# A change to a kernel

A Trainium2 kernel in raw Bass. Each change is traced through the code before it is run; then its result is given, and at the end why.

## The inputs

The reference program's inputs, by name, type and shape:

~~~text
x: float32 [6250, 256]
src: int32 [100000]
dst: int32 [100000]
L0_gnn_W0: float32 [256, 256]
L0_gnn_b0: float32 [256]
L0_gnn_g0: float32 [256]
L0_gnn_beta0: float32 [256]
L0_gnn_W1: float32 [256, 256]
L0_gnn_b1: float32 [256]
L0_gnn_g1: float32 [256]
L0_gnn_beta1: float32 [256]
L0_mix_w_qkv: float32 [768, 256, 5]
L0_mix_bn_gamma: float32 [768]
L0_mix_bn_beta: float32 [768]
L0_mix_w_dw: float32 [768, 1, 5]
L0_mix_w_pw: float32 [768, 32, 1]
L0_mix_w_res: float32 [256, 512, 1]
L0_mix_b_res: float32 [256]
L0_ffn_W_fx: float32 [256, 512]
L0_ffn_b_fx: float32 [512]
L0_ffn_W_x: float32 [256, 512]
L0_ffn_b_x: float32 [512]
L0_ffn_W_slice: float32 [64, 64]
L0_ffn_b_slice: float32 [64]
L0_ffn_W_q: float32 [64, 64]
L0_ffn_W_k: float32 [64, 64]
L0_ffn_W_v: float32 [64, 64]
L0_ffn_W_out: float32 [512, 256]
L0_ffn_b_out: float32 [256]
L0_ffn_temperature: float32 [1, 8, 1, 1]
~~~

## The kernel

This version passes the check below. Parts that the changes do not touch are left out, as marked.

~~~python
import concourse.bass as bass
from concourse import mybir
from contextlib import ExitStack
F32 = mybir.dt.float32
BF16 = mybir.dt.bfloat16
I32 = mybir.dt.int32
U16 = mybir.dt.uint16
ALU = mybir.AluOpType
ACT = mybir.ActivationFunctionType
AX = mybir.AxisListType
N, D = 6250, 256
P = 128
PT, NT = 125, 50
E = 100000
EQ = E // PT
NCK = 8
PADKEY = 480.0
GRP = 8
NGA = 784
NGRP = NGA // GRP
QS = 4
QS_LOG = 2
NSL = 992
NQ = NSL // QS
SUM_BANKS = ((3, 4, 5, 7), (6, 7))
QUADS_A_TILE = 5
SUMMED = 34
EQ_RING = 4
NSG = NSL // GRP
NPK = 3
# ... lines 31 to 36 stand in the diff
AHEAD = 2
XR = 4
SLOTS = 2 * (NM - 1) + 13
CH3 = 3 * D
NG = 16
H, HD, G = 8, 64, 64
HG = H * G
LN_EPS = 1e-5
MAXN = 0.9999899864196777
ATANH_MAXN = 6.102372169494629
PARTS = (slice(0, 112), slice(112, PT))
def rows_dma(eng, dst, src, sem):
    for p in PARTS:
        eng.dma_start(dst[p], src[p]).then_inc(sem, 16)
GRAM_TILES = dict(zip([(level, back) for level in range(8, 14) for back in range(2)],
                      ((0, 1), (1, 6), (6, 8), (8, 13), (13, 16), (16, 21), (21, 25), (25, 30), (30, 35), (35, 40), (40, 45), (45, 50))))
HIN = 6
# ... lines 54 to 58 left out
Y_TILES = dict(zip(Y_ENDS, zip([Y_FIRST] + list(Y_ENDS.values()), Y_ENDS.values())))
# ... lines 60 to 68 left out
assert sum(GROUPS) == NT
STAGES = ("W", "N", "M", "L", "D", "C", "Q", "V", "X", "Z", "R", "S", "B", "H", "T", "U", "O")
AFTER = {"O": "W", "T": "U", "H": "T", "B": "H", "X": "Z", "D": "C", "L": "D", "M": "L", "N": "M", "W": "N", "R": "S", "Q": "V"}
PE_COST = {"O": 1.2, "W": 1.6, "L": 2.1, "D": 0.6, "H": 1.6, "T": 0.6}
DVE_COST = {"N": 1.6, "M": 1.4, "X": 1.9, "Z": 1.0, "S": 1.3, "V": 1.3, "B": 0.45, "U": 0.5, "R": 0.2, "Q": 0.4}
# ... lines 74 to 80 left out
LATE_TICKS = {"U": (184, 191, 194, 199, 204, 209, 214, 219, 224, 229, 234, 239, 244, 247),
# ... lines 82 to 94 left out
              "N": (216, 220, 221, 225, 230, 232, 237, 241, 245, 245, 247, 249, 250, 253),
              "W": (220, 221, 224, 227, 231, 234, 239, 242, 247, 247, 248, 250, 251, 254),
              "O": (226, 227, 231, 232, 240)}
def second_layer_plan():
    starts = [sum(GROUPS[:g]) for g in range(len(GROUPS))]
    group_of = [g for g, n in enumerate(GROUPS) for _ in range(n)]
    at, nxt, plan = {}, {st: 0 for st in STAGES}, []
# ... lines 102 to 106 left out
    while nxt["O"] < NT:
# ... lines 108 to 110 left out
        for st in STAGES + tuple(CLOSE_STAGES if close else ""):
            while nxt[st] < counts[st]:
# ... lines 113 to 121 left out
                if any(at.get(one, tick + 1) > latest for one in need):
                    break
                if st in room and k >= room[st][0] and at.get((room[st][1], k - room[st][0]), tick) >= tick:
# ... lines 125 to 127 left out
                if st not in "SRVQ" and k and tick - at[st, k - 1] < (EVEN_PACE if tick < EVEN_UNTIL else 1):
# ... lines 129 to 132 left out
                at[st, k] = tick
# ... lines 134 to 154 left out
    for tick, items in late.items():
        left = sorted(items, key=lambda item: (first_tile(item), ORDER_IN_TICK.index(item[0])))
        while left:
            item = next(item for item in left if not any(one in left for one in needed(*item)))
            left.remove(item)
            plan[tick].append(item)
    return plan[:max(late) + 3], at, starts
PLAN, AT, GROUP_START = second_layer_plan()
FLAT = [item for items in PLAN for item in items]
LOGITS_AHEAD = {k: sum(st == "L" for st, _ in FLAT[:FLAT.index(("O", k))]) for k in range(TURNS_FROM)}
TURNS_AHEAD = {k: sum(st == "O" for st, _ in FLAT[:FLAT.index(("L", k))]) for k in range(NT)}
BANK_READS = {item: n + 1 for n, item in enumerate([i for i in FLAT if i[0] in "THD"])}
FIRST_GROUPS = [10, 10, 10, 10, 5, 3, 1, 1]
FIRST_START = [sum(FIRST_GROUPS[:g]) for g in range(len(FIRST_GROUPS))]
ROOTS = {item: n + 1 + 1 + len(FIRST_GROUPS) for n, item in enumerate([i for i in FLAT if i[0] in "SV"])}
def moved_at(tick):
    before = lambda n, lo, hi: PLAN[tick - n] if lo <= tick - n < min(hi, len(PLAN)) else []
# ... lines 172 to 178 left out
Z_FROM, Z_EACH = 112, 5
def scaled_halves():
    at, half = [], Z_FROM
    for g, n in enumerate(FIRST_GROUPS):
        half = max(half, VAR_HALF[g] + 2)
        for _ in range(n):
            if at[-Z_EACH:] == [half] * Z_EACH:
                half += 1
            at.append(half)
    return at
# ... lines 189 to 191 left out
GROUP_OF = [g for g, n in enumerate(GROUPS) for _ in range(n)]
def group_tiles(g):
    return slice(GROUP_START[g], GROUP_START[g] + GROUPS[g])
class Order:
    def __init__(self, eng, sem):
        self.eng, self.sem, self.count = eng, sem, 0
    def link(self, ins):
        ins.then_inc(self.sem, 1)
        self.count += 1
        self.eng.wait_ge(self.sem, self.count)
# ... lines 202 to 210 left out
    def turn(self):
        self.eng.sem_clear(self.sem)
# ... lines 213 to 224 left out
def at_slot(i, k):
    t, odd = divmod(i - k, 2)
# ... lines 227 to 229 left out
def window(step, slot):
    for half in range(max(HALVES, SLOTS)):
        if half < HALVES:
            step(half)
        if half < SLOTS:
            slot(half)
def live(i, lag, n=NT):
    if isinstance(i, int):
        return i - lag if 0 <= i - lag < n else None
    return i - lag
def gps_kernel(nc, a, out):
    ctx = ExitStack()
    with ctx:
        def sb(name, shape, dt=F32):
            return ctx.enter_context(nc.sbuf_tensor(name, shape, dt))
        def sem(name):
            return ctx.enter_context(nc.semaphore(name))
        x_d = a["x"].rearrange("(p t) c -> p t c", t=NT)
        x2_d = nc.dram_tensor("x2_rows", (N, D), F32, kind="Internal").ap().rearrange("(p t) c -> p t c", t=NT)
        out_d = out.rearrange("(p t) c -> p t c", t=NT)
# ... lines 250 to 255 stand in the diff
        nodes = nodes_all[0:PT, :].rearrange("p (t c) -> p t c", c=D)
        big = whole[:, NT * 257:]
        ffw = whole[0:PT, 0:2 * NT * 257].rearrange("p (h t c) -> p t h c", h=2, c=257)[:, :, :, 0:D]
        turned = whole[:, 0:2 * NT * 257].rearrange("p (h t c) -> p t h c", h=2, c=257)[:, :, :, 0:2 * PT]
# ... lines 260 to 267 stand in the diff
        arena_b = sb("arena_b", [P, 16 * 257 + 2 * GRP * PT])
        def carve(arena, at, shape, dt=F32, parts=P):
            n = 1
            for s in shape:
                n *= s
            words = n if dt in (F32, I32) else (n + 1) // 2
            v = arena[0:parts, at:at + words]
            if dt != F32:
                v = v.bitcast(dt)
            if len(shape) == 2:
                v = v.rearrange("p (a b) -> p a b", b=shape[1])
            elif len(shape) == 3:
                v = v.rearrange("p (a b c) -> p a b c", b=shape[1], c=shape[2])
            return v, at + words
        keys, o = carve(arena_a, 0, [2, NCK * P])
        e_src, o = carve(arena_a, o, [EQ], I32, PT)
        code, o = carve(arena_a, o, [EQ], I32, PT)
        reach, _ = carve(arena_a, o - EQ, [NGRP], I32, NT)
        reach_f, _ = carve(arena_a, o - EQ + NGRP, [NGRP], F32, NT)
        idle_f, _ = carve(arena_a, o - EQ + 2 * NGRP, [NGRP], F32, NT)
        bins, o = carve(arena_a, 4750 - 7 * (NT + 1), [7, NT + 1])
        assert o <= 4750
        s_dst, o = carve(arena_a, 0, [NGA], I32)
        s_row, o = carve(arena_a, o, [NSL])
        assert o <= 2 * NCK * P - 2 * (NQ // PACK)
        slot_row, o = carve(arena_a, 2 * NCK * P, [NSL], I32, 1)
        need_row, o = carve(arena_a, o, [2, NQ], U16, 1)
        tile_row, o = carve(arena_a, o, [NQ], F32, 1)
        pack_row, _ = carve(arena_a, 2 * NCK * P - 2 * (NQ // PACK), [NQ // PACK], I32, 1)
# ... lines 297 to 302 stand in the diff
        pick, _ = carve(arena_b, 2 * NSL, [NPK, NSL])
        bin_f, _ = carve(arena_b, 2 * NSL, [EQ], F32, PT)
        counted, o = carve(arena_b, 2 * NSL + EQ, [EQ], F32, PT)
        bin_b, o = carve(arena_b, o, [EQ], BF16, PT)
        ident_b, o = carve(arena_b, o, [PT + 1], BF16, PT)
        ident_b = ident_b[:, 0:PT]
        sizes, o = carve(arena_b, o, [3, NT])
        assert o <= 5 * NSL
        eq_ring = [carve(arena_b, 2 * NSL + EQ + k * EQ // 2, [EQ], BF16, PT)[0] for k in range(2)]
        eq_ring += [carve(arena_a, NCK * P + k * EQ // 2, [EQ], BF16, PT)[0] for k in range(2)]
        wstage, _ = carve(arena_b, 5 * NSL, [2, 2, D])
        split_f, o = carve(arena_b, 5 * NSL, [(NCK - 1) * P])
        shift_col, o = carve(arena_b, o, [P], F32, NT)
        minus_p, o = carve(arena_b, o, [P], F32, NT)
        assert o <= 16 * 257 + 2 * GRP * PT
        split_i = keys.bitcast(I32)
        gam, o = carve(arena_b, 16 * 257 + 2 * GRP * PT - 2 * D, [D], F32, PT)
# ... lines 320 to 328 left out
        bins_i = sb("bins_i", [P, 2, NT + 1], I32)
        tile_cols = sb("tile_cols", [NT, 6])
        pair_end, last_step, first_less, tile_quads, idle_before = (tile_cols[:, k:k + 1] for k in (0, 2, 3, 4, 5))
        lane = sb("lane", [P, 1], I32)
        block_id = sb("block_id", [P, NCK], I32)
        sign = sb("sign", [P, 7])
        sign_b = sb("sign_b", [P, 3, NCK])
        flip = sb("flip", [P, 6])
        flip_b = sb("flip_b", [P, 4, NCK])
# ... lines 338 to 343 left out
        split, wa = carve(big, 0, [4, CH3], F32, 3)
        split_bf, wa = carve(big, wa, [3, CH3], BF16, 3)
        wqkv, wa = carve(big, wa, [2, CH3])
        wqkv_flat = big[:, wa - 2 * CH3:wa]
        wblock, wa = carve(big, wa, [6, P])
        wblock_flat = big[:, wa - 6 * P:wa]
        wres, wa = carve(big, wa, [4, D])
        wres_flat = big[:, wa - 4 * D:wa]
        bres, wa = carve(big, wa, [D], F32, PT)
        qbias3, wa = carve(big, wa, [CH3], BF16, 3)
        wres_stage, wa = carve(big, wa, [2, 2 * D])
        bn_gam, wa = carve(big, wa, [CH3])
        bn_bet, wa = carve(big, wa, [CH3])
        pw_stage, wa = carve(big, wa, [6, 32])
        pw_turned, wa = carve(big, wa, [6, 32])
        dw_stage, wa = carve(big, wa, [6, 5])
        assert wa <= NT * 257
        hin, _ = carve(big, NT * 257, [HIN, 257], F32, PT)
        y_ring, wa = carve(big, NT * 257 + HIN * 257, [Y_PARTS * Y_PART, D], F32, PT)
        yT_ring, wa = carve(big, wa, [4, PT])
        assert wa <= NT * 257 + 6 * 5 * D
        wq_stage, wa = carve(big, NT * 257, [6, 5 * D])
        prod, wa = carve(big, wa, [4, CH3])
        chunk_row, _ = carve(big, wa, [NSL], F32, 1)
        cov, wa = carve(big, wa, [2, D])
        mu, wa = carve(big, wa, [D])
        muT, wa = carve(big, wa, [2])
        offT, wa = carve(big, wa, [2])
        off_row, wa = carve(big, wa, [D], F32, 1)
        assert wa <= NT * 257 + NT * D
        e_tmp, wa = carve(big, NT * 257 + 6 * 5 * D, [2, EQ], I32, PT)
        less, _ = carve(big, wa, [NT, NT], BF16)
        upper, wa = carve(big, NT * 257 + 6 * 5 * D + 4 * CH3 + 2 * D + D + 4 + D, [NCK * P // 2])
        assert wa <= NT * 257 + NT * D
# ... lines 378 to 383 left out
        junk, o = carve(nodes_all, o, [2 * CH3], F32, PT)
        hin_w, o = carve(nodes_all, o, [2, D], F32, PT)
        ft, o = carve(nodes_all, o, [2, D], F32, PT)
        assert o <= NT * D
        wqkv_w, o = carve(arena_b, 2 * D + 4 * PT, [2, CH3])
        wqkv_w_flat = arena_b[:, o - 2 * CH3:o]
        wblock_w, o = carve(arena_b, o, [6, P])
        wblock_w_flat = arena_b[:, o - 6 * P:o]
        wres_w, o = carve(arena_b, o, [4, D])
        wres_w_flat = arena_b[:, o - 4 * D:o]
        bres_w, o = carve(arena_b, o, [D], F32, PT)
        qbias_w, o = carve(arena_b, o, [CH3], BF16, 3)
        b0_row, o = carve(arena_b, o, [D], F32, PT)
        assert o <= 16 * 257 + 2 * GRP * PT - 2 * D
        away_b, o = carve(arena_b, 0, [GRP, PT], BF16)
        u_two, o = carve(arena_b, o, [2, D], F32, PT)
# ... lines 400 to 413 stand in the diff
        wxT, o = carve(nodes_all, o, [4, D])
        lsplit, o = carve(nodes_all, o, [4, HG], F32, 3)
        lsplit_bf, o = carve(nodes_all, o, [3, HG], BF16, 3)
        lbrow, o = carve(nodes_all, o, [HG], F32, 3)
        bo_row, o = carve(nodes_all, o, [D], F32, 3)
        gb_row, o = carve(nodes_all, o, [D], F32, 3)
        turned_cols, o = carve(nodes_all, o, [P], F32, NT)
        assert o <= NT * D
        w_fx, o = carve(arena_a, 0, [2, HG])
        w_out, o = carve(arena_a, o, [H, D], F32, HD)
        b_fx, o = carve(arena_a, o, [HG], F32, 1)
        beta_row, o = carve(arena_a, o, [HG], F32, 1)
        assert o <= 4750
        m_out, _ = carve(arena_b, 16 * 257 + 2 * GRP * PT - 4 * D, [4, D])
        x2_all = mixo
        tok, o = carve(arena_b, 0, [4, 257])
# ... lines 430 to 437 left out
        assert o <= 16 * 257 + 2 * GRP * PT - 4 * D
# ... lines 439 to 447 left out
        few = sb("few", [PT, NT], I32)
# ... lines 449 to 452 left out
        order_row = sb("order_row", [1, NT], I32)
        ps = ctx.enter_context(nc.psum_tensor("ps", [P, 8, 512], F32))
        sems = {}
        def s(name):
            if name not in sems:
                sems[name] = sem(name)
            return sems[name]
        sort_buf = {}
        at = 1 + sum(range(1, 8))
        for level in range(8, 18):
            sort_buf[level] = ((at + 1) % 2, (at + 1 + level - 7) % 2)
            at += 1 + (level - 7) + 7
        def run_halves(v, width, gap):
            g = v[:, 0:width].rearrange("p (g c) -> p g c", c=2 * gap)
            return g[:, :, 0:gap], g[:, :, gap:2 * gap]
        def tile_numbers(engine):
            held = {}
            def tile_of(k):
                part = k // 16
                if part not in held:
                    held.clear()
                    _, held[part] = nc.values_load_multi_w_load_instructions(
                        order_row[0:1, part * 16:min(part * 16 + 16, NT)], [engine], min_val=0, max_val=NT - 1,
# ... lines 476 to 481 stand in the diff
        def first_rows_stored(engine):
            for g in range(NT // 10):
                engine.wait_ge(s(f"x1_stored{g}"), 160)
        def all_mix_stored(engine):
            engine.wait_ge(s("mix_tiles_done"), 1)
            for par in range(2):
                engine.wait_ge(s(f"mix_stored{par}"), 16 * parity_count(NM - 1 - (NM - 1 - par) % 2))
        block = ctx.enter_context(nc.Block())
        @block.sync
        def _(sp):
            sp.dma_start(e_src, a["src"].rearrange("(p c) -> p c", c=EQ)).then_inc(s("edges_loaded"), 16)
            sp.dma_start(code, a["dst"].rearrange("(p c) -> p c", c=EQ)).then_inc(s("edges_loaded"), 16)
            for k in range(5):
                rows_dma(sp, nodes[:, 10 * k:10 * k + 10, :], x_d[:, 10 * k:10 * k + 10, :], s(f"nodes_back{k}"))
            for l in range(2):
                sp.dma_start(wstage[:, l, :, :], a[f"L0_gnn_W{l}"].rearrange("(b p) d -> p b d", p=P)).then_inc(s("gw_loaded"), 16)
            sp.dma_start(wq_stage, a["L0_mix_w_qkv"].rearrange("(j p) c k -> p j (c k)", p=P)).then_inc(s("wq_loaded"), 16)
            mix = lambda name: a[f"L0_mix_{name}"]
            ffn = lambda name: a[f"L0_ffn_{name}"]
            for dst, src in ((wres_stage, mix("w_res").rearrange("(b p) c k -> p b (c k)", p=P)),
# ... lines 502 to 506 left out
                sp.dma_start(dst, src).then_inc(s("small_loaded"), 16)
            for dst, src in ((w_small[0:HD, 0, :], ffn("W_slice")),
                             (w_small[HD:P, 0, :], ffn("W_slice")),
                             (w_small[0:HD, 1, :], ffn("W_q")),
                             (w_small[0:HD, 2, :], ffn("W_k")),
                             (w_small[0:HD, 3, :], ffn("W_v")),
                             (b_x8[:, :], ffn("b_x").rearrange("(h c) -> h c", c=HD)),
                             (b_sl[:, :], ffn("b_slice").partition_broadcast(3)),
                             (inv_temp[:, :], ffn("temperature").rearrange("a h b c -> (a h b c)").partition_broadcast(P))):
                sp.dma_start(dst, src).then_inc(s("ffn_loaded"), 16)
            def store_xn(k):
                sp.wait_ge(s("xn_ready"), 10 * (k + 1))
                rows_dma(sp, xn_d[:, 10 * k:10 * k + 10, :], nodes[:, 10 * k:10 * k + 10, :], s("xn_stored"))
            def store_y(k):
                sp.wait_ge(s("xw_kept"), Y_PART * (k + 1))
                rows_dma(sp, table_d[0][:, Y_PART * k:Y_PART * (k + 1), :],
                         y_ring[:, Y_PART * (k % Y_PARTS):Y_PART * (k % Y_PARTS + 1), :], s(f"y_stored{k % Y_PARTS}"))
# ... lines 524 to 535 stand in the diff
                sp.dma_start(dst, a[src].partition_broadcast(PT)).then_inc(s("gamma_loaded"), 16)
            def free_slots(l, first):
                _, quads_before = nc.values_load_multi_w_load_instructions(
                    free_row[0:1, l, first:first + 16], [mybir.EngineType.SP], min_val=1, max_val=2 * NQ,
                    skip_runtime_bounds_check_because="a sum of clamped counts, held to one or more by a maximum before it is stored")
                return quads_before
            for first in range(0, NGRP - RG, 16):
                quads_before = free_slots(0, first)
                for grp in range(first, min(first + 16, NGRP - RG)):
# ... lines 545 to 550 stand in the diff
            all_mix_stored(sp)
            sp.wait_ge(s("z_ready"), NT)
            sp.dma_start(gam, a["L0_gnn_g1"].partition_broadcast(PT)).then_inc(s("gamma_loaded"), 16)
            sp.dma_start(bet, a["L0_gnn_beta1"].partition_broadcast(PT)).then_inc(s("gamma_loaded"), 16)
            sp.dma_start(wx_stage, ffn("W_x").rearrange("(k p) n -> p k n", p=P)).then_inc(s("first_ffn_loaded"), 16)
# ... lines 556 to 561 stand in the diff
                for grp in range(first, min(first + 16, NGRP - RG)):
# ... lines 563 to 568 stand in the diff
            for dst, src in ((w_fx, ffn("W_fx").rearrange("(k p) n -> p k n", p=P)),
                             (w_out, ffn("W_out").rearrange("(h c) n -> c h n", c=HD)),
                             (b_fx, ffn("b_fx").rearrange("(o n) -> o n", o=1))):
                sp.dma_start(dst, src).then_inc(s("ffn_loaded"), 16)
            for par in range(2):
                sp.wait_ge(s(f"x2_stored{par}"), 16 * (NT // 2))
            for k in range(5):
                rows_dma(sp, x2_all[:, 10 * k:10 * k + 10, :], x2_d[:, 10 * k:10 * k + 10, :], s(f"nodes_back{k}"))
            tile_of = tile_numbers(mybir.EngineType.SP)
            for k in range(NT):
                tile = tile_of(k)
                sp.wait_ge(s("out_ready"), k + 1)
                for p in PARTS:
                    sp.dma_start(out_d[p, tile, :], x2_all[p, k, :].unsqueeze(1)).then_inc(s("out_stored"), 16)
            sp.wait_ge(s("out_stored"), 32 * NT)
            sp.wait_ge(s("xn_stored"), 160)
            y_all_stored(sp)
            first_rows_stored(sp)
        @block.gpsimd
        def _(pool):
# ... lines 589 to 594 left out
            po.link(pool.memset(ident[:, :], 0.0))
            po.link(pool.affine_select(out=ident[:, :], in_=ident[:, :], compare_op=ALU.not_equal, fill=1.0, base=0,
                                       pattern=[[-1, P]], channel_multiplier=1))
            po.link(pool.iota(iota_row[:, :], [[1, PT]], **iota))
            po.link(pool.iota(tcmp, [[1, NSL]], **iota))
            po.link(pool.memset(minus_p, -float(P)))
            po.link(pool.memset(counts[:, 0:1], 0.0))
            po.link(pool.iota(lane[:, :], [[0, 1]], base=0, channel_multiplier=1))
            po.link(pool.iota(block_id[:, :], [[1, NCK]], base=0, channel_multiplier=0))
            po.link(pool.iota(place[:, 0:(NSL // P) * P], [[0, NSL // P], [1, P]], base=0, channel_multiplier=-1, allow_small_or_imprecise_dtypes=True))
            po.link(pool.iota(place[:, (NSL // P) * P:NSL], [[1, NSL % P]], base=0, channel_multiplier=-1, allow_small_or_imprecise_dtypes=True))
            pool.sem_inc(s("consts_set"), 1)
            pool.wait_ge(s("prods_ready"), 1)
            po.link(pool.iota(chunk_row, [[1, NSL]], base=1, channel_multiplier=0, allow_small_or_imprecise_dtypes=True))
            pool.sem_inc(s("consts_set"), 1)
            def gather_group(l, grp):
# ... lines 611 to 617 stand in the diff
                        bass.IndirectOffsetOnAxis(ap=s_dst[:, n:n + 1], axis=0)).then_inc(s(f"gathered{slot}"), 16)
            for l in range(2):
                if l == 0:
                    pool.wait_ge(s("dst_ready"), 1)
                    pool.wait_ge(s("ring_free"), 1)
                    y_all_stored(pool)
                else:
                    pool.wait_ge(s("ring_free"), 2)
                    first_rows_stored(pool)
                for grp in range(NGRP):
                    gather_group(l, grp)
        @block.scalar
        def _(act):
            ao = Order(act, s("act_order"))
            act.wait_ge(s("bins_ready"), 1)
            act.wait_ge(s("consts_set"), 1)
# ... lines 634 to 652 left out
            def normalize(first, stop):
                for t in range(first, stop):
# ... lines 655 to 667 left out
            def keep_tiles(level, back):
                if (level, back) in Y_TILES:
                    first, stop = Y_TILES[level, back]
                    turned, made = y_banks(level, back)
                    for t in range(first, stop + 1):
                        if t < stop:
                            keep_turned(t, turned)
                        if t > first:
# ... lines 676 to 686 left out
            for level in range(8, 18):
                gap = 1 << (level - 8)
                blocks = NCK - 1 if level <= 14 else NCK
# ... lines 690 to 710 left out
                if level == 13:
                    act.wait_ge(s("stats_made"), STATS["gram"])
                    act.activation(offT.unsqueeze(2), ps[:, 6:8, D:257], ACT.Copy, scale=1.0 / N).then_inc(s("off_ready"), 1)
                    act.activation(cov, ps[:, 6:8, 0:D], ACT.Copy, scale=1.0 / N).then_inc(s("cov_ready"), 1)
# ... lines 715 to 720 left out
            act.activation(split_f, split_i[:, 1, 0:(NCK - 1) * P], ACT.Copy).then_inc(s("halves_ready"), 1)
# ... lines 722 to 726 left out
            for l in range(2):
                def first_half(grp):
                    for k in range(GRP // 2):
                        act.activation(away_b[:, k, :], iota_row[:, :], ACT.Abs, bias=s_row[:, grp * GRP + k:grp * GRP + k + 1])
                def onehots(grp, rest=False, l=l):
                    made = (grp - RG + 1) * (GRP // QS) + NQ * l
# ... lines 733 to 735 left out
                    for k in range(GRP // 2 if rest else 0, GRP):
                        ins = act.activation(far[:, k, :], iota_row[:, :], ACT.Abs, bias=s_row[:, grp * GRP + k:grp * GRP + k + 1])
                    ao.link(ins)
                    ao.link(act.activation(onehot[:, GRP * (grp % RG):GRP * (grp % RG + 1), :], far, ACT.Relu, scale=-1.0, bias=ones[:, 0:1]))
# ... lines 740 to 810 left out
                act.wait_ge(s("rows_ready"), 2)
                act.wait_ge(s("ring_free"), l + 1)
                if l == 0:
                    y_all_stored(act)
                    act.wait_ge(s("xn_stored"), 160)
                y_tile, store_tile = tile_numbers(mybir.EngineType.Activation), tile_numbers(mybir.EngineType.Activation)
# ... lines 817 to 854 left out
                x1_tile, base_tile = tile_numbers(mybir.EngineType.Activation), tile_numbers(mybir.EngineType.Activation)
# ... lines 856 to 877 left out
                def second_step(st, k):
# ... lines 879 to 891 left out
                    if st == "Z":
# ... lines 893 to 895 left out
                        act.activation(th_ring[:, k % 2, :], acc[:, k, 0:D], ACT.Tanh).then_inc(s("tanh_done"), 1)
# ... lines 897 to 902 left out
                    if st == "D":
# ... lines 904 to 906 left out
                        act.activation(xlT_ring, ps[:, 5, 0:2 * PT].rearrange("p (k c) -> p k c", k=2), ACT.Copy).then_inc(s("bank5_read"), 1)
# ... lines 908 to 913 left out
                if l == 0:
                    load_rows(0)
                    load_rows(1)
                    for grp in range(AHEAD):
                        onehots(grp)
# ... lines 919 to 928 left out
                else:
                    factor_root()
                    for grp in range(AHEAD):
                        onehots(grp)
                    first_rows_stored(act)
# ... lines 934 to 947 left out
                    assert all(st not in "UX" for items in PLAN[-2:] for st, k in items)
# ... lines 949 to 980 left out
        def _(pe):
# ... lines 982 to 1006 left out
            for n in range(12):
                k, j = divmod(n, 6)
# ... lines 1009 to 1012 left out
            for n in range(8):
                k, b = divmod(n, 2)
# ... lines 1015 to 1020 left out
            def keep_busy(bank, n, width=4 * P):
                for _ in range(n):
# ... lines 1023 to 1037 left out
            def y_tiles(first, stop, turned, made):
                for t in range(first, stop + 1):
                    if t < stop:
                        turn_tile(t, turned)
                    if t > first:
# ... lines 1043 to 1091 left out
            for level in range(8, 18):
                blocks = NCK - 1 if level <= 14 else NCK
# ... lines 1094 to 1111 left out
                if level == 17:
                    blocks = NCK - 1
                    pe.matmul(ps[0:1, 3, 3 * P:3 * P + NGRP], ones[0:NT, 0:1], reach_f, start=True, stop=True)
# ... lines 1115 to 1146 left out
            pe.wait_ge(s("halves_ready"), 1)
            for j in range((NSL + P - 1) // P):
                ns = slice(j * P, min(j * P + P, NSL))
                at = ps[:, 4 + j // 4, j % 4 * P:j % 4 * P + ns.stop - ns.start]
                back = [k for k in range(NPK) if 0 <= j - k < NCK - 1]
                pe.matmul(at, minus_p, tcmp[:, ns], start=True, stop=False)
                for k in back:
                    mm = pe.matmul(at, split_f[:, (j - k) * P:(j - k + 1) * P], pick[:, k, ns], start=False, stop=(k == back[-1]))
            mm.then_inc(s("pairs_made"), 1)
            pe.wait_ge(s("weights_moved"), 5)
            pe.wait_ge(s("rows_ready"), 2)
            for l in range(2):
                pe.wait_ge(s("agg_added_credit"), l + 1)
                loaded = {}
                def products(half):
                    for q in (2 * half, 2 * half + 1):
# ... lines 1163 to 1170 stand in the diff
                    loaded["slots"], loaded["needs"] = slots, needs
                def quad_of(at, l=l):
                    r, k = divmod(at, ROUND // QS)
                    if k == 0:
                        load_numbers(r)
                    slots, needs = loaded["slots"], loaded["needs"]
                    q, banks, width = at + NQ * l, SUM_BANKS[l], 257 - l
                    if k * QS % GRP == 0:
                        pe.wait_ge(s("onehot_ready"), 2 * r + k * QS // GRP + 1 + NSG * l)
                    pe.wait_ge(s("landed"), needs[k])
                    if at >= len(banks):
                        pe.wait_ge(s("agg_added"), q - len(banks) + 1)
                    for n in range(QS):
                        mm = pe.matmul(ps[0:PT, banks[at % len(banks)], 0:width], onehot[:, ROUND * (r % 2) + QS * k + n, :],
                                       gat[:, bass.ds(slots[QS * k + n], 1), 0:width].squeeze(), start=(n == 0), stop=(n == QS - 1))
# ... lines 1186 to 1252 left out
                def set_up(tick):
# ... lines 1254 to 1265 left out
                    if tick == 2:
                        pe.wait_ge(s("first_ffn_loaded"), 48)
                        for n in range(8):
                            j, k = divmod(n, 2)
# ... lines 1270 to 1281 left out
                def second_step(st, k):
# ... lines 1283 to 1303 left out
                    if st == "L":
# ... lines 1305 to 1310 left out
                        for n in range(2):
                            mm = pe.matmul(ps[0:PT, 4, :], xlT_ring[:, n, :], wc[:, n, :], start=False, stop=(n == 1))
# ... lines 1313 to 1399 left out
        def _(dve):
            do = Order(dve, s("dve_order"))
            link = do.link
            bit_i = bins_i[:, 0, 0:NCK]
            dve.wait_ge(s("consts_set"), 1)
            for j in range(7):
                link(dve.tensor_scalar(bins_i[:, 1, j:j + 1], lane[:, :], j, 1, ALU.arith_shift_right, ALU.bitwise_and))
            link(dve.tensor_scalar(sign[:, :], bins_i[:, 1, 0:7], 2.0, -1.0, ALU.mult, ALU.add))
            link(dve.tensor_tensor(flip[:, :], sign[:, 0:6], sign[:, 1:7], ALU.mult))
            for j in range(3):
                link(dve.tensor_scalar(bit_i, block_id[:, :], j, 1, ALU.arith_shift_right, ALU.bitwise_and))
# ... lines 1411 to 1417 left out
            link(dve.scalar_tensor_tensor(out=bin_f, in0=quot, scalar=-float(NT), in1=e_src, op0=ALU.mult, op1=ALU.add))
# ... lines 1419 to 1422 left out
            for t in range(SUMMED, NT):
                link(dve.tensor_scalar(eq_ring[2 + t % 2], bin_b, float(t), 0.0, ALU.is_lt, ALU.add, accum_out=counts[0:PT, t:t + 1]))
            do.mark(dve.memset(counts[0:PT, NT:NT + 1], float(EQ)))
            do.wait()
            dve.sem_inc(s("counts_ready"), 1)
            def take_ranks():
# ... lines 1429 to 1443 left out
                for t in range(NT):
                    if t >= EQ_RING:
                        dve.wait_ge(s("eq_used"), t - EQ_RING + 1)
                    dve.tensor_scalar(eq_ring[t % EQ_RING], bin_b, float(t), rank[0:PT, t:t + 1], ALU.is_equal, ALU.mult).then_inc(s("eq_made"), 1)
                    if t == EQ_RING:
# ... lines 1449 to 1452 left out
                        link(dve.tensor_scalar(perm[:, :], iota_row[0:NT, 0:NT], rank_cols[:, 1:2], None, ALU.is_equal))
# ... lines 1454 to 1458 left out
                link(dve.tensor_tensor(keys.bitcast(I32)[0:PT, 0, 0:EQ], bin_i, code, ALU.bitwise_or))
# ... lines 1460 to 1506 left out
            dve.tensor_scalar(c0, c2, float(D), 1e-30, ALU.mult, ALU.max).then_inc(s("norm2_ready"), 1)
# ... lines 1508 to 1532 left out
            width = (NCK - 1) * P
# ... lines 1534 to 1603 left out
            for level in range(8, 18):
                blocks = NCK - 1 if level <= 14 else NCK
# ... lines 1606 to 1615 left out
                assert cur == sort_buf[level][0]
# ... lines 1617 to 1629 left out
                assert cur == sort_buf[level][1]
                dve.sem_inc(s("columns_merged"), 1)
                if level == 15:
# ... lines 1633 to 1637 left out
                    do.mark(dve.tensor_scalar(ceil_i, quads_to, float(P - 1), None, ALU.add))
# ... lines 1639 to 1646 left out
                    do.mark(dve.tensor_scalar(ceil_i[:, T], quads[:, T], float(QS - 1), None, ALU.add))
                    do.mark(dve.tensor_tensor(held[:, 0:NT], floor_i[:, 0:NT], quads[:, T], ALU.add))
                    do.mark(dve.memset(held[:, NT:NT + 1], float(NGA)))
                    do.mark(dve.tensor_scalar(first7[:, T], floor_i[:, 0:NT], -float(GRP - 1), None, ALU.add))
# ... lines 1651 to 1655 left out
                    do.mark(dve.tensor_scalar(idle[:, T], bin_id[:, T], float(QUADS_A_TILE), None, ALU.mult))
                    do.mark(dve.memset(quads_to[:, NT:NT + 1], float(NQ)))
                    do.mark(dve.tensor_scalar(held, held, 1.0, None, ALU.max))
                    do.wait()
                    link(dve.tensor_tensor_scan(quads_to[:, NT - 1:0:-1], moved[:, NT:1:-1], idle[:, NT - 1:0:-1], float(NQ), ALU.add, ALU.min))
# ... lines 1661 to 1664 left out
                    link(dve.tensor_scalar(quads_to, quads_to, float(QS), None, ALU.mult))
# ... lines 1666 to 1669 left out
                if level == 16:
# ... lines 1671 to 1673 left out
                    link(dve.tensor_scalar(reach, iota_row[0:NT, 0:NGRP], float(GRP), first_less, ALU.mult, ALU.subtract))
# ... lines 1675 to 1696 left out
            link(dve.tensor_scalar(s_dst, keys.bitcast(I32)[:, 1, 0:NGA], 8191, None, ALU.bitwise_and))
            dve.sem_inc(s("dst_ready"), 1)
            y_all_stored(dve)
            link(dve.memset(gat[:, :, D:257], 1.0))
            dve.engine_nop().then_inc(s("ring_free"), 1)
            dve.wait_ge(s("tiles_made"), 1)
            halved = lambda ap: ap.rearrange("p (k c) -> p k c", k=2)
            do.mark(dve.tensor_scalar(tile_row, ps[0:1, 5, 0:NQ], float(NT - 1), None, ALU.min))
            do.mark(dve.tensor_tensor(halved(pick[:, 0, :]), ps[:, 6:8, 0:NSL // 2], halved(place), ALU.is_equal))
            dve.wait_ge(s("columns_turned"), 20)
            width = (NCK - 1) * P
            turned = ps[:, 2:4, :].rearrange("p a b -> p (a b)").bitcast(I32)[:, 0:width]
            dve.tensor_scalar(split_i[:, 1, 0:width], turned, 13, 8191, ALU.arith_shift_right, ALU.bitwise_and).then_inc(s("halves_split"), 1)
            for k in range(1, NPK):
                do.mark(dve.scalar_tensor_tensor(out=halved(pick[:, k, :]), in0=ps[:, 6:8, 0:NSL // 2], scalar=-float(k * P), in1=halved(place),
                                                 op0=ALU.add, op1=ALU.is_equal))
            do.wait()
            dve.sem_inc(s("picks_made"), 1)
            dve.wait_ge(s("tiles_made"), 2)
            dve.wait_ge(s("consts_set"), 2)
            link(dve.scalar_tensor_tensor(out=halved(chunk_row), in0=ps[0:1, 6:8, 0:NSL // 2], scalar=-1.0, in1=halved(chunk_row), op0=ALU.mult, op1=ALU.add))
            link(dve.scalar_tensor_tensor(out=halved(chunk_row), in0=ps[0:1, 0:2, 0:NSL // 2], scalar=bins[0:1, 5, 0:1], in1=halved(chunk_row), op0=ALU.add, op1=ALU.min))
            in_word = lambda ap, k: ap.rearrange("p (w c) -> p w c", c=PACK)[:, :, k]
            for k in (2, 1, 0):
                link(dve.scalar_tensor_tensor(out=in_word(tile_row, k), in0=in_word(tile_row, k + 1), scalar=64.0, in1=in_word(tile_row, k),
                                              op0=ALU.mult, op1=ALU.add))
            do.mark(dve.tensor_scalar(slot_row, chunk_row, -1.0, None, ALU.add))
            last_of_quad = chunk_row.rearrange("p (q c) -> p q c", c=QS)[:, :, QS - 1]
            for l in range(2):
# ... lines 1726 to 1732 stand in the diff
            link(dve.memset(acc[:, 32:NT, :], 0.0))
            dve.wait_ge(s("pairs_made"), 1)
            dve.wait_ge(s("halves_ready"), 1)
            link(dve.tensor_scalar(s_row, ps[:, 4:6, :].rearrange("p a b -> p (a b)")[:, 0:NSL], -1.0, None, ALU.mult))
            dve.sem_inc(s("rows_ready"), 1)
            def clear_rows(g):
                dve.wait_ge(s(f"x1_stored{g}"), 160)
                link(dve.memset(acc[:, 10 * g:10 * g + 10, :], 0.0))
            for l in range(2):
                if l == 0:
                    link(dve.memset(acc[:, 0:16, :], 0.0))
                    dve.wait_ge(s("weights_moved"), 5)
                    link(dve.memset(acc[:, 16:32, :], 0.0))
                else:
                    dve.engine_nop().then_inc(s("ring_free"), 1)
                    all_mix_stored(dve)
# ... lines 1749 to 1754 left out
                def addition(at, l=l):
                    if at % (16 * PACK) == 0:
                        _, loaded = nc.values_load_multi_w_load_instructions(
                            pack_row[0:1, at // PACK:min(at // PACK + 16, NQ // PACK)], [mybir.EngineType.DVE], min_val=0, max_val=64 ** PACK - 1,
                            skip_runtime_bounds_check_because="four tile numbers of six bits, each held to NT - 1 by a minimum")
                        words[:] = loaded
                    q, banks, width = at + NQ * l, SUM_BANKS[l], 257 - l
                    word = words[at // PACK % 16]
                    to = acc[:, bass.ds(((word >> (6 * (at % PACK))) & 63).with_bounds(min_val=0, max_val=NT - 1), 1), 0:width]
# ... lines 1764 to 1766 left out
                    dve.tensor_tensor(to, ps[0:PT, banks[at % len(banks)], 0:width].unsqueeze(1), to, ALU.add).then_inc(s("agg_added"), 1)
# ... lines 1768 to 1830 left out
                def add_bias(k):
                    if k == 0:
                        dve.wait_ge(s("gamma_loaded"), 48)
                    row = x1_ring[:, k % X1_RING, :]
                    dve.wait_ge(s(f"x1_row{k % X1_RING}"), 16 * (k // X1_RING + 1))
                    do.mark(dve.tensor_tensor(row, row, b0_row, ALU.add))
# ... lines 1837 to 1904 left out
                def second_step(st, k, tick):
                    row = acc[:, k, 0:D]
                    if st == "U":
# ... lines 1908 to 1911 left out
                        dve.scalar_tensor_tensor(out=u_two[:, k % 2, :], in0=row, scalar=rdeg[:, k:k + 1], in1=x1_ring[:, k % X1_RING, :],
                                                 op0=ALU.mult, op1=ALU.add).then_inc(s("u_ready"), 1)
                    if st == "B":
                        dve.wait_ge(s("bank5_read"), BANK_READS["H", k])
                        do.mark(dve.bn_stats(lnst[:, k, :], row))
# ... lines 1917 to 1929 left out
                    if st == "Z":
                        link(dve.scalar_tensor_tensor(out=row, in0=row, scalar=mean[:, k:k + 1], in1=gam, op0=ALU.subtract, op1=ALU.mult))
                        dve.scalar_tensor_tensor(out=row, in0=row, scalar=cols[:, 2, k:k + 1], in1=bet, op0=ALU.mult, op1=ALU.add).then_inc(s("z_ready"), 1)
                    if st == "X":
# ... lines 1934 to 1938 left out
                        do.mark(dve.scalar_tensor_tensor(out=row, in0=th_ring[:, k % 2, :], scalar=1.0, in1=row, op0=ALU.add, op1=ALU.mult))
                        do.wait()
                        dve.tensor_tensor(row, row, base, ALU.add).then_inc(s("x2_made"), 1)
                        dve.wait_ge(s("x2_made"), k + 1)
                        do.mark(dve.bn_stats(lnst[:, k, :], row))
# ... lines 1944 to 1952 left out
                    if st == "N":
# ... lines 1954 to 1997 left out
def kernel(**inputs):
# ... lines 1999 to 2004 left out
    for name, value in inputs.items():
        value = _np.ascontiguousarray(value)
        arrays[f"in_{name}_dram"] = value
        args[name] = nc.dram_tensor(f"in_{name}_dram", value.shape, _mybir.dt.from_np(value.dtype), kind="ExternalInput").ap()
    out = nc.dram_tensor("out_0_dram", (N, D), _mybir.dt.float32, kind="ExternalOutput").ap()
# ... lines 2010 to 2012 left out
~~~

## The check

Each version is built for the chip and then run in the instruction-level simulator with its race detector on. The run must end, and the outputs must be finite and agree with the reference within bounds. A version can fail by a data race, a semaphore race, a deadlock, NaN or inf, wrong values, a read of memory that it has not written, or a refusal by the build. The simulator fills memory that was never written with NaN and refuses most reads of bytes that still belong to an earlier tile. The race detector takes semaphore waits and drains, with what follows from them, as order. Queue order serves between TensorE's matmuls and transposes, except in the row-tile case below; on another engine it does not order a compute instruction's write after an earlier compute instruction's read, whatever the distance. It also counts as data races, when nothing orders them, two engines on one PSUM bank and 32-partition quadrant, reads included; two matmuls from different row tiles of one tiling mode into one bank and quadrant; and two Pool instructions in which different Q7 cores both read or both write the same 16 partitions, the cores being counted from each operand's start partition. A wait on an engine's compute instruction covers its earlier compute instructions. Most reads of SBUF or PSUM bytes last written under another tensor's name are refused, padding included.

## Change 1, to the kernel above

~~~diff
--- before.py
+++ after.py
@@ -31,6 +31,11 @@
 ROUND = 16
 PACK = 4
 RG = 4
+FED_EVERY = 64
+FED_CHUNKS = NGA // FED_EVERY
+FED_SLOT = RG * GRP
+FED_GROUPS = FED_EVERY // GRP
+FED_BATCH = 16
 UNR = 5
 NM = NT
 HALVES = 2 * NSL // ROUND
@@ -250,6 +255,7 @@
         table = [nc.dram_tensor(f"table{l}", (N, D), F32, kind="Internal").ap() for l in range(2)]
         table_d = [t.rearrange("(p t) c -> p t c", t=NT) for t in table]
         xn_d = nc.dram_tensor("xn_rows", (N, D), F32, kind="Internal").ap().rearrange("(p t) c -> p t c", t=NT)
+        fed_d = nc.dram_tensor("fed_numbers", (FED_CHUNKS, P), I32, kind="Internal").ap()
         mix_d = nc.dram_tensor("mix_rows", (N, D), F32, kind="Internal").ap().rearrange("(p t) c -> p t c", t=NT)
         whole = sb("whole", [P, 3 * NT * 257])
         nodes_all = whole[:, 0:NT * D]
@@ -260,8 +266,8 @@
         acc = big[0:PT, 0:NT * 257].rearrange("p (t c) -> p t c", c=257)
         mixo = big[0:PT, NT * 257:NT * 257 + NT * D].rearrange("p (t c) -> p t c", c=D)
         ring_at = NT * 257
-        gat = big[:, ring_at:ring_at + RG * GRP * 257].rearrange("p (k c) -> p k c", c=257)
-        hot_at = ring_at + RG * GRP * 257
+        gat = big[:, ring_at:ring_at + (FED_SLOT + 1) * 257].rearrange("p (k c) -> p k c", c=257)
+        hot_at = ring_at + (FED_SLOT + 1) * 257
         onehot = big[:, hot_at:hot_at + RG * GRP * PT].rearrange("p (k c) -> p k c", c=PT)
         assert hot_at + RG * GRP * PT <= NT * 257 + NT * D
         arena_a = sb("arena_a", [P, 4750])
@@ -297,6 +303,7 @@
         free_row, o = carve(arena_a, o, [2, NGRP], U16, 1)
         assert o <= 4750 - 7 * (NT + 1)
         free_end = o
+        fed_rows = arena_a[1:1 + FED_CHUNKS, 2 * NCK * P:2 * NCK * P + P].bitcast(I32)
         away, _ = carve(arena_b, 0, [GRP, PT])
         tcmp, _ = carve(arena_b, 0, [NSL], F32, NT)
         place, _ = carve(arena_b, NSL, [NSL])
@@ -400,14 +407,14 @@
         uT_two, o = carve(arena_b, o, [4, PT])
         wc, o = carve(arena_b, o, [2, HG])
         xl_ring, o = carve(arena_b, o, [XL_RING, 257], F32, PT)
-        xlT_ring, o = carve(arena_b, o, [2, PT])
+        th_ring, o = carve(arena_b, o, [2, D], F32, PT)
         x_ring, o = carve(arena_b, o, [BASE_RING, D], F32, PT)
         mix_ring, o = carve(arena_b, o, [BASE_RING, D], F32, PT)
         assert o <= 16 * 257 + 2 * GRP * PT - 2 * D
-        th_ring, o = carve(big, hot_at + RG * GRP * PT, [2, D], F32, PT)
-        assert o <= 2 * NT * 257
+        assert hot_at + RG * GRP * PT <= 2 * NT * 257
         x1_ring, o = carve(arena_a, free_end, [X1_RING, D], F32, PT)
         by_rank, o = carve(arena_a, o, [NT], F32, PT)
+        xlT_ring, o = carve(arena_a, o, [2, PT])
         assert o <= 4750
         wx_stage, o = carve(nodes_all, 20 * D, [2, HG])
         wxT_flat = nodes_all[:, o:o + 4 * D]
@@ -476,6 +483,8 @@
                         skip_runtime_bounds_check_because="a tile's number, a sum of one-hot products")
                 return bass.ds(held[part][k % 16], 1)
             return tile_of
+        def gathered_by_pool(grp):
+            return GRP - 1 if grp % FED_GROUPS == FED_GROUPS - 1 else GRP
         def y_all_stored(engine):
             for j in range(Y_PARTS):
                 engine.wait_ge(s(f"y_stored{j}"), 32 * len(range(j, NT // Y_PART, Y_PARTS)))
@@ -524,12 +533,38 @@
             for store, k in ((store_xn, 0), (store_y, 0), (store_y, 1), (store_xn, 1), (store_y, 2), (store_xn, 2), (store_y, 3),
                              (store_xn, 3), (store_xn, 4), (store_y, 4), (store_y, 5), (store_y, 6), (store_y, 7), (store_y, 8), (store_y, 9)):
                 store(k)
-            sp.wait_ge(s("rows_ready"), 1)
+            def feed_rows(l, batch):
+                j, first = divmod(batch * FED_BATCH, P)
+                _, rows = nc.values_load_multi_w_load_instructions(
+                    fed_rows[j:j + 1, first:first + FED_BATCH], [mybir.EngineType.SP], min_val=0, max_val=N - 1,
+                    skip_runtime_bounds_check_because="thirteen bits of a key that hold the number of a row")
+                for n in range(FED_BATCH):
+                    p = first + n
+                    sp.dma_start(gat[p:p + 1, FED_SLOT, 0:D], table[l][bass.ds(rows[n], 1), :]).then_inc(s("fed"), 16)
+            def feed_behind(l, grp):
+                j, at = divmod(grp + 1, FED_GROUPS)
+                if j < FED_CHUNKS and at < FED_GROUPS - 1:
+                    for batch in (0, 1) if at == 0 else (at + 1,):
+                        feed_rows(l, j * (P // FED_BATCH) + batch)
             def tell_landed(l, grp):
                 slot = grp % RG
-                per_layer = (NGRP - slot + RG - 1) // RG
-                sp.wait_ge(s(f"gathered{slot}"), (grp // RG + 1 + per_layer * l) * (16 * GRP))
+                of_slot = range(slot, NGRP, RG)
+                landed = lambda groups: 16 * sum(gathered_by_pool(g) for g in groups)
+                sp.wait_ge(s(f"gathered{slot}"), landed(range(slot, grp + 1, RG)) + l * landed(of_slot))
+                if gathered_by_pool(grp) < GRP:
+                    sp.wait_ge(s("fed"), 16 * P)
+                    sp.sem_clear(s("fed"))
                 sp.sem_inc(s("landed"), GRP)
+            sp.wait_ge(s("dst_ready"), 1)
+            fed_of = s_dst.rearrange("p (g c) -> p g c", c=GRP)[:, FED_GROUPS - 1:FED_GROUPS * FED_CHUNKS:FED_GROUPS, GRP - 1]
+            sp.dma_start(fed_d.rearrange("j p -> p j"), fed_of, allow_slow_non_contiguous=True).then_inc(s("numbers_out"), 16)
+            sp.wait_ge(s("numbers_out"), 16)
+            sp.dma_start(fed_rows, fed_d).then_inc(s("numbers_back"), 16)
+            sp.wait_ge(s("numbers_back"), 16)
+            sp.wait_ge(s("ring_free"), 1)
+            y_all_stored(sp)
+            feed_behind(0, -1)
+            sp.wait_ge(s("rows_ready"), 1)
             tell_landed(0, 0)
             sp.wait_ge(s("rows_ready"), 2)
             for dst, src in ((b0_row, "L0_gnn_b0"), (gam, "L0_gnn_g0"), (bet, "L0_gnn_beta0")):
@@ -545,6 +580,7 @@
                     tell_landed(0, grp + 1)
                     sp.wait_ge(s("agg_made"), quads_before[grp - first])
                     sp.sem_inc(s("slots_free"), 1)
+                    feed_behind(0, grp)
             for grp in range(NGRP - RG + 1, NGRP):
                 tell_landed(0, grp)
             sp.wait_ge(s("agg_added"), NQ)
@@ -556,6 +592,9 @@
             sp.dma_start(bo_row, ffn("b_out").partition_broadcast(3)).then_inc(s("first_ffn_loaded"), 16)
             sp.dma_start(gb_row, a["L0_gnn_b1"].partition_broadcast(3)).then_inc(s("first_ffn_loaded"), 16)
             sp.wait_ge(s("ffn_loaded"), 8 * 16)
+            sp.wait_ge(s("ring_free"), 2)
+            first_rows_stored(sp)
+            feed_behind(1, -1)
             tell_landed(1, 0)
             for first in range(0, NGRP - RG, 16):
                 quads_before = free_slots(1, first)
@@ -563,6 +602,7 @@
                     tell_landed(1, grp + 1)
                     sp.wait_ge(s("agg_made"), quads_before[grp - first])
                     sp.sem_inc(s("slots_free"), 1)
+                    feed_behind(1, grp)
             for grp in range(NGRP - RG + 1, NGRP):
                 tell_landed(1, grp)
             sp.wait_ge(s("agg_made"), 2 * NQ)
@@ -611,7 +651,7 @@
                 slot = grp % RG
                 if grp >= RG:
                     pool.wait_ge(s("slots_free"), (grp - RG + 1) + (NGRP - RG) * l)
-                for k in range(GRP):
+                for k in range(gathered_by_pool(grp)):
                     n = grp * GRP + k
                     pool.indirect_dma_start(
                         gat[:, GRP * slot + k, 0:D], None, table[l],
@@ -1163,8 +1203,8 @@
                         quad_of(q)
                 def load_numbers(r, l=l):
                     _, slots = nc.values_load_multi_w_load_instructions(
-                        slot_row[0:1, r * ROUND:(r + 1) * ROUND], [mybir.EngineType.PE], min_val=0, max_val=RG * GRP - 1,
-                        skip_runtime_bounds_check_because="five bits of a number")
+                        slot_row[0:1, r * ROUND:(r + 1) * ROUND], [mybir.EngineType.PE], min_val=0, max_val=FED_SLOT,
+                        skip_runtime_bounds_check_because="five bits of a number, plus one where all six are set")
                     _, needs = nc.values_load_multi_w_load_instructions(
                         need_row[0:1, l, r * (ROUND // QS):(r + 1) * (ROUND // QS)], [mybir.EngineType.PE], min_val=1, max_val=2 * NGA,
                         skip_runtime_bounds_check_because="a chunk's number plus one, held to the tile's last by a minimum")
@@ -1726,7 +1766,10 @@
                 do.mark(dve.tensor_scalar(need_row[:, l, :], last_of_quad, float(NGA * l), None, ALU.add))
                 do.mark(dve.tensor_scalar(free_row[:, l, :], ps[0:1, 3, 3 * P:3 * P + NGRP], 1.0, float(NQ * l), ALU.max, ALU.add))
             do.wait()
+            fed_step = chunk_row.bitcast(I32)
+            link(dve.tensor_scalar(fed_step, slot_row, FED_EVERY - 1, None, ALU.bitwise_and))
             link(dve.tensor_scalar(slot_row, slot_row, RG * GRP - 1, None, ALU.bitwise_and))
+            link(dve.scalar_tensor_tensor(out=slot_row, in0=fed_step, scalar=float(FED_EVERY - 1), in1=slot_row, op0=ALU.is_equal, op1=ALU.add))
             link(dve.tensor_copy(pack_row, in_word(tile_row, 0)))
             dve.sem_inc(s("rows_ready"), 1)
             scaled_weights()
~~~

### Trace

1. Hunks in order.
- Constants: FED_EVERY 64, FED_CHUNKS 784//64 = 12, FED_SLOT 32, FED_GROUPS 8, FED_BATCH 16.
- `fed_d`: internal DRAM [12, 128] int32.
- `gat` grows to 33 slots, so `hot_at` moves up 257 words.
- `fed_rows`: `arena_a` partitions 1..12, words 2048..2175.
- `th_ring` moves from `big` to `arena_b`; `xlT_ring` moves from `arena_b` to `arena_a`.
- `gathered_by_pool`: 7 for groups 7, 15, ..., 95, else 8.
- SP: `feed_rows`, `feed_behind`, a new `tell_landed`, the trip through DRAM, and semaphores `fed`, `numbers_out`, `numbers_back`.
- SP loops of both layers call `feed_behind`; layer 1 adds waits on `ring_free` 2 and `first_rows_stored`.
- Pool issues 7 gathers in a fed group.
- PE: slot bound 32. DVE: `slot_row` becomes 32 for chunks 63 mod 64, through `fed_step` over `chunk_row`.

2. Space in `big`. `ring_at` = 12850; `hot_at` = 12850 + 33*257 = 21331; `onehot` ends at 25331. The limits are 25650 and 25700, so both asserts hold.

3. Space in `arena_a`. `free_end` = 2048 + 992 + 248 + 248 + 98 = 3634. With X1_RING = 3: 3634 + 768 + 50 + 250 = 4702, within 4750. With 4 the assert would fail. X1_RING is on a line left out.

4. Space in `arena_b`, limit 6112 - 512 = 5600. `away_b` 500, `u_two` 1012, `uT_two` 1512, `wc` 2536, then 257*XL_RING + 512 + 512*BASE_RING. Rings of 3 and 3 give 5355; 2 and 4 give 5610, which is refused. The ring sizes are left out. With 3 and 3 the old total was 5093, leaving 507 words, too few for 512: that would explain swapping the two buffers instead of adding one. No refusal is shown.

5. Does `xlT_ring` collide in `arena_a`? `w_fx`, `w_out`, `b_fx`, `beta_row` end at 4096; with three `x1_ring` rows it starts at 4452. `bins` (4393..4750) lies beneath. Its last printed read, `scalar=bins[0:1, 5, 0:1]`, precedes `rows_ready`, and D writes `xlT_ring` only in layer 1. Closed for the printed lines.

6. `th_ring` at 3307..3819 (rings of 3) lies over `wres_w` (3316..4340). The printed uses are stages Z and X of the second layer, and the old `xlT_ring` and `x_ring` stood on the same bytes in that layer. Whether left-out code of layer 0 uses `th_ring` cannot be told.

7. Who else owns slot 32, 21074..21330? `prod` starts at 20530, with row 1 at 21298; `e_tmp` spans 20530..22130. `less` starts at 22130. The DVE memset `gat[:, :, D:257]` now also writes 21330, in `prod` row 1, and the fed rows write before `scaled_weights()`. The former memset already wrote 20816 and 21073 in row 0, and the former gathers after `ring_free` 1 covered row 0 up to 21073. So row 0 was already dead there; row 1 is an operand of the same products, whose readers are left out. No printed line reads it later.

8. Is column 256 of slot 32 set before layer 0 reads width 257? The memset is linked over all 33 slots, then `ring_free` is incremented. DMA writes only `0:D`. Closed. Layer 1 reads width 256.

9. Numbers. `s_dst` viewed by groups of 8, `[7:96:8, 7]`, gives columns 63, 127, ..., 767: shape [128, 12], matching `fed_d` turned. SP waits `dst_ready`, which follows a linked write. The return DMA is issued after `numbers_out` 16, and the register loads come after `numbers_back` 16. This is the completion wait that the Trainium skill (DMA: Bandwidth & Descriptors) requires of a DMA reading what another wrote. The element-wise layout costs 1536 descriptors over its engines, far below 65,535 each.

10. Does `fed_rows` tread on live bytes? `e_src` held 2048..2847, consumed by linked DVE work before the sort; `slot_row` is on partition 0, `fed_rows` on 1..12. Later `w_out` (1024..3071, partitions 0..63) overwrites it. SP issues that load after `agg_made` 2*NQ, long after its own register loads produced the addresses of DMAs whose completion it awaited. Closed.

11. Feeding by hand. `feed_behind(0, -1)`: j 0, at 0, batches 0 and 1. grp 0: batch 2. grp 5: at 6, batch 7. grp 6: at 7, none. Total 8*16 = 128 rows. grp 7: j 1, batches 8 and 9. Middle: grp 47 starts j 6, batches 48 and 49, `divmod(768, 128)` = (6, 0). Last: grp 87 starts j 11; grp 93 gives `divmod(94, 8)` = (11, 6), batch 95, j 11, first 112. The loop ends at 93, so all 128 are issued before `tell_landed(0, 95)`. j stays below 12.

12. Deadlock? At grp 6 `tell_landed(0, 7)` waits `fed` 2048, all issued by the end of grp 5. At grp 14 it is group 15, with feeds from grp 7..13. The wait for freeing grp comes after landing grp+1, as in the old loop, and a feed never waits on its own chunk. No cycle.

13. Counts. Group 7: slot 3 expects 16*(8+7) = 240; Pool issues 8 then 7. Group 3 expects 128. At group 95 the slot total is 16*(12*8+12*7) = 2880; layer 1 adds that same 2880 through `landed(of_slot)`. The Pool's group 11 on slot 3 waits for `slots_free` 8, after group 7 was told. Matches.

14. Is `sp.sem_clear(s("fed"))` a semaphore race? Exactly 128 increments of 16 are outstanding and the wait is for 2048, so all have arrived. The next increment is issued by SP after the clear: grp 7 follows grp 6. SP is the only waiter. After group 95 the value is 0 for layer 1. Closed.

15. Overwrite of slot 32. Chunk 127's rows are issued from the end of grp 7 on, after `agg_made` reached `quads_before[7]`, the same condition that frees group 7 for Pool. Chunk 63 belongs to group 7, so PE has finished with it. The earlier DMAs were covered by the `fed` wait. PE reads chunk 63 only after `landed` covers it, and `landed` for group 7 is raised after the `fed` wait. For layer 1, SP has waited `agg_added` NQ, `ring_free` 2 and `first_rows_stored`, the last two being Pool's own waits for the table. Closed.

16. Slot arithmetic. Chunk 63: &63 = 63, &31 = 31, plus 1 = 32. Chunk 31: stays 31. Chunk 767: 767 & 63 = 63, giving 32. `fed_step` overwrites `chunk_row` only after `do.wait()` covers the marked reads for `need_row`, and each new op is linked. Values are below 2^24, exact in the fp32 ALU. `onehot` overlaps `chunk_row` (23602..24593), but ACT waits `rows_ready` 2, and `rows_ready` 1 already follows these links. Closed.

17. Other operands. Destination `gat[p:p+1, 32, 0:256]` and source one table row are both [1, 256]. A plain DMA copy may address any partition. `max_val=FED_SLOT` fits 33 slots. SP holds 16 counts plus 16 row numbers; ACT already creates two readers of 16. Three semaphores are added; the total cannot be formed.

18. Weighing. The riskiest new access is the refill of slot 32 in place, closed by `sp.wait_ge(s("agg_made"), quads_before[grp - first])` and by the `fed` wait before the clear. Remaining doubt lies in left-out ring sizes and readers of `prod` row 1. No printed line fails; a pass is forecast.

Verdict before the run: it passes the check (chance of passing: 75 in 100).

### Result

The version passed the check. It also gave the right result on a Trainium2 chip.

## Why change 1 passed

A near version failed with a data race:

~~~text
RaceCondition: Single-core race (core 0)
WRITE(whole) without proper synchronization with prior op READ(whole) which is PE instruction #4928, but this WRITE is only synchronized with PE instructions through #4926. The current op is SDMA packets on HWDGE queue of SP (qSPDynamicHW) engines 0,1,2,3,4,5,6,7,8,9,10,11,12,13,14,15 (#3152 on engine 0).
Prior Instruction I-66263 :  PE Matmult out=[dt.float32@ps_set+2048:[[4096, 125], [1, 512]]] in=[dt.float32@arena_b_set+1512:[[6112, 128], [1, 512]], dt.float32@whole_set+38181:[[38550, 128], [1, 125]]] start_tensor_calc=False stop_tensor_calc=False tile_size=(128, 128) tile_position=(0, 0) 
[cut]
~~~

From that version to this one:

~~~diff
--- before.py
+++ after.py
@@ -304,4 +304,5 @@
         assert o <= 4750 - 7 * (NT + 1)
         free_end = o
+        fed_rows = arena_a[1:1 + FED_CHUNKS, 2 * NCK * P:2 * NCK * P + P].bitcast(I32)
         away, _ = carve(arena_b, 0, [GRP, PT])
         tcmp, _ = carve(arena_b, 0, [NSL], F32, NT)
@@ -411,9 +412,8 @@
         mix_ring, o = carve(arena_b, o, [BASE_RING, D], F32, PT)
         assert o <= 16 * 257 + 2 * GRP * PT - 2 * D
-        xlT_ring, o = carve(big, hot_at + RG * GRP * PT, [2, PT])
-        assert o <= 2 * NT * 257
+        assert hot_at + RG * GRP * PT <= 2 * NT * 257
         x1_ring, o = carve(arena_a, free_end, [X1_RING, D], F32, PT)
         by_rank, o = carve(arena_a, o, [NT], F32, PT)
-        fed_rows, o = carve(arena_a, o, [P], I32, FED_CHUNKS)
+        xlT_ring, o = carve(arena_a, o, [2, PT])
         assert o <= 4750
         wx_stage, o = carve(nodes_all, 20 * D, [2, HG])
~~~

The ring grew by 257 words, so `hot_at + RG * GRP * PT` rose from 25074 to 25331. The 512-word `th_ring` would then end at 25843, above `2 * NT * 257` = 25700. A buffer had to leave or shrink there.

The near version put `xlT_ring` at that place: `big` 25331..25580, inside `mixo`, which ends at 25650. In `whole` that is 12850 + 25331 = 38181, the message's `whole_set+38181`. Its matmul writes `ps_set+2048`, bank 4, and reads `wc` at `arena_b_set+1512`: stage L. The SP-queue write is the reload of `x2_all` (which is `mixo`), rows 40..49, words 23090..25649: no other printed SP load after the second layer's L steps begin writes those bytes.

The last wait of SP before that reload is for `x2_stored`, and none of its earlier printed waits covers the last L steps. Storing x2 does not wait for the later L that reads `xlT_ring`; the message shows PE covered through #4926, not #4928. The deciding rule is the checker's, as stated by the message: a write needs order after an earlier read.

Here `xlT_ring, o = carve(arena_a, o, [2, PT])` keeps that reader off the reloaded bytes. In the kernel before the change, `th_ring` also lay in `mixo`, at 25074..25585. Its reader is the X step that makes x2, so `x2_stored` covered it.

The trace in hindsight. The forecast was right. No single step decided it; the in-place refill of slot 32 (steps 11 to 15) closes soundly. No false number was found on recount.

The place where the near version broke was not tested: steps 4 to 6 follow `xlT_ring` and `th_ring` into the arenas, but never ask what `x2_all` reloads over the tail of `big`.

Steps 3, 4 and 6 rested on left-out ring sizes, step 7 on left-out readers of `prod`, step 17 on an unformed semaphore total. The pass settles these for the simulator: the build took the sizes and no race was reported. The chip run gave the right result, but does not by itself prove order.

To carry over. When a growing buffer pushes a scratch ring to another place, list every later DMA that rewrites the candidate bytes, and check that its semaphore wait covers the last reader of that particular ring, not only of the ring that stood there before.
